# A change to a kernel

A Trainium2 kernel in raw Bass. Each change is traced through the code before it is run; then its result is given, and at the end why.

## The inputs

From the reference program:

~~~python
kernel_name = 'mk_flamingo_gated_d4_seqx_r8_dc3a0c'
~~~

The reference program's inputs, by name, type and shape:

~~~text
x: float32 [8, 128, 128]
ctx_1024: float32 [8, 128, 128]
_lenS2: int32 [8]
mask_BxSxS2_bf0: bool [8, 128, 128]
mask_BxSxS2_ik0: int32 [8, 128, 128]
g_xattn: float32 [4]
g_ffn: float32 [4]
L0_xattn_Wq: float32 [16, 64, 128]
L0_xattn_Wk: float32 [16, 64, 128]
L0_xattn_Wv: float32 [16, 64, 128]
L0_xattn_Wo: float32 [128, 1024]
L0_ffn_w_gate: float32 [512, 128]
L0_ffn_w_up: float32 [512, 128]
L0_ffn_w_down: float32 [128, 512]
L1_xattn_w_q: float32 [128, 128]
L1_xattn_w_k: float32 [128, 128]
L1_xattn_w_v: float32 [128, 128]
L1_xattn_w_o: float32 [128, 128]
L1_xattn_b_o: float32 [128]
L1_ffn_Wg: float32 [128, 8]
L1_ffn_W1: float32 [8, 128, 512]
L1_ffn_b1: float32 [8, 512]
L1_ffn_W2: float32 [8, 512, 128]
L1_ffn_b2: float32 [8, 128]
L2_xattn_W: float32 [128, 128]
L2_xattn_b: float32 [128]
L2_ffn_W_fc: float32 [512, 128]
L2_ffn_ln_w: float32 [512]
L2_ffn_ln_b: float32 [512]
L2_ffn_W_proj: float32 [128, 512]
L3_xattn_w_q: float32 [128, 128]
L3_xattn_b_q: float32 [128]
L3_xattn_w_k: float32 [128, 128]
L3_xattn_b_k: float32 [128]
L3_xattn_w_v: float32 [128, 128]
L3_xattn_b_v: float32 [128]
L3_xattn_w_o: float32 [128, 128]
L3_xattn_b_o: float32 [128]
L3_ffn_norm1_w: float32 [128]
L3_ffn_w1: float32 [512, 128]
L3_ffn_act_scale: float32 [1]
L3_ffn_act_bias: float32 [1]
L3_ffn_norm2_w: float32 [512]
L3_ffn_w2: float32 [128, 512]
~~~

## The kernel

This version passes the check below. Parts that the changes do not touch are left out, as marked.

~~~python
from contextlib import ExitStack
import concourse.bass as bass
from concourse import mybir
F32 = mybir.dt.float32
BF16 = mybir.dt.bfloat16
I32 = mybir.dt.int32
U8 = mybir.dt.uint8
U32 = mybir.dt.uint32
ALU = mybir.AluOpType
ACT = mybir.ActivationFunctionType
AX = mybir.AxisListType
P = 128
B = 8
N = B * P
H = 16
DK0 = 64
DK = P // H
GH = 4
G = H // GH
VW = DK + 1
VW0 = DK0 + 1
F = 512
# ... lines 23 to 35 left out
PACK_FIRST = dict(ident=P, ones=P, causal=P, hmask=GH, bk_3=1, bq_3=1, gates=8, x=N, ctxT=N, wkT_1=P, wkT_3=P, wvT_13=2 * P)
PACK_ATT0 = dict(wkT_0=H * DK0, wqT_0=H * DK0, wvT_0=H * DK0, woT_0=H * DK0)
PACK_REST = dict(kiota=P, utri=P, eiota=NE, piota=1, act_sb=2, lnw_2=FT, wg=NE, lnb_2=FT,
                 wqT_1=P, woT_1=P, wqT_3=P, woT_3=P, woT_2=P, bo_1=P, bo_2=P, bo_3=P)
PACK_FFN = dict(gateT=F, upT=F, downT=F, fcT=F, projT=F, w1T=F, w2T=F, nw1=P, nw2=F)
PACK_CTX = dict(ctx=N, b2T=NE)
PACKS = [PACK_FIRST, PACK_ATT0, PACK_REST, PACK_FFN, PACK_CTX]
ROWS = dict(bv_3=P)
# ... lines 44 to 48 left out
        self.b, self.rep, self.k = b, rep, rep % 2
# ... lines 50 to 53 left out
        self.sem, self.per, self.base = sem, per, base
# ... lines 55 to 67 left out
def walk(eng, plan, stages, before={}, after={}, run=lambda layer, fn, it, *args: fn(it, *args)):
    def stage(layer, s, loop, lag, fn, *args):
        rep = s - lag
# ... lines 71 to 76 left out
    def slot(layer, s, entries, loop=None):
# ... lines 78 to 83 left out
    def single(layer, s, loop=None):
# ... lines 85 to 87 left out
    for what in plan:
        if what[0] == "steps":
            for at in what[1]:
                before.get(at, lambda: None)()
# ... lines 92 to 94 left out
            for at in what[1]:
                after.get(at, lambda: None)()
# ... lines 97 to 105 left out
AT0 = dict(xt=0, k0=0, k1=1, q0=1, q1=1, v0=0, v1=0, ot0=0, ot1=1, y=1, q=1, ot=0)
RED_DONE = len(TERNARY) + 6
EXPERT_BUFS = 5
A0, F0, A1, ROUTE, MOE, A2, F2, A3, F3 = range(9)
# ... lines 110 to 112 left out
PLAN = (steps_of({F0: 4, A1: 8, ROUTE: 12, A0: 0})
        + [("steps", [(MOE, s)]) for s in range(NE + LAG[MOE])]
        + steps_of({A3: 8, A2: 0, F2: 4, F3: 12}))
def build(nc, packs, rows_d, mask0_d, mask1_d, lens_d, experts_d, xrows_d, yrows_d, out_d):
    with ExitStack() as ctx:
        def sb(name, shape, dt=F32):
            return ctx.enter_context(nc.sbuf_tensor(name, shape, dt))
# ... lines 120 to 122 left out
        def events(layer, **per):
            out = {}
            for name, n in per.items():
                key = f"{KIND[layer]}_{name}"
                s, base = shared.get(key) or (sem(key), 0)
# ... lines 128 to 130 left out
        col = {}
        packed = []
        for n, pack in enumerate(PACKS):
# ... lines 134 to 136 left out
            for name, w in pack.items():
                col[name] = tile[:, at:at + w]
                at += w
        x_sb = col["x"].rearrange("p (b d) -> p b d", b=B)
        ctxT = col["ctxT"].rearrange("p (b t) -> p b t", b=B)
        ctx_tok = col["ctx"].rearrange("p (b d) -> p b d", b=B)
        ident = col["ident"]
        ones = col["ones"]
# ... lines 145 to 159 left out
        ones_w = sb("ones_w", [P, 2 * VSTEP - DK])
        zero_b = sb("zero_b", [P, 1], BF16)
        stats = [sb(f"stats{n}", [P, 2, STATS]) for n in range(2)]
        mv = [sb(f"mv{n}", [P, 2, 2]) for n in range(2)]
        stats_h = sb("stats_h", [P, 2, STATS])
        mv_h = sb("mv_h", [P, 2, 2])
        rstd = [sb(f"rstd{n}", [P, 2, 4]) for n in range(2)]
        xn = [sb(f"xn{n}", [P, 2, P]) for n in range(2)]
        xnT = [sb(f"xnT{n}", [P, 2, P]) for n in range(2)]
        kz = sb("kz", [P, 2, 2 * H * DK0])
        kz0 = kz[:, 0, :].rearrange("p (k n) -> p k n", k=2)
        qz = sb("qz", [P, 2, F])
        qT = sb("qT", [P, 2, H * DK0])
        va0 = sb("va0", [P, 2, H, VW0])
        late = va0[:, :, :, :].rearrange("p k h n -> p (k h n)")
        at = 0
        def spare(*shape):
            nonlocal at
            n = 2
            for w in shape:
                n *= w
            view = late[:, at:at + n]
            at += n
            if len(shape) == 1:
                return view.rearrange("p (k n) -> p k n", k=2)
            return view.rearrange("p (k a n) -> p k a n", k=2, a=shape[0])
        for _ in (A2, F2):
            xn.append(spare(P))
            xnT.append(spare(P))
            stats.append(spare(STATS))
            mv.append(spare(2))
            rstd.append(spare(4))
        prob2, probT2, mx2, rden2 = spare(P), spare(P), spare(2), spare(2)
        hid_f2, hT_f2 = qT[:, :, 0:F], qT[:, :, F:2 * F]
# ... lines 194 to 199 stand in the diff
        minus_half = sb("minus_half", [P, 1])[:, 0:1]
        minus_magic = sb("minus_magic", [P, 1])[:, 0:1]
        xm = sb("xm", [P, 2, P])
        xqT = sb("xqT", [P, 2, P], BF16)
        qs = sb("qs", [P, 2, 8])
        hs = sb("hs", [P, 2, 8])
        hid = sb("hid", [P, 2, F])
        hid2 = sb("hid2", [P, 2, F])
        sg = sb("sg", [P, 2, F])
        hqT = sb("hqT", [P, 2, F], BF16)
        tern = {n: sb(f"t_{n}", [P, F], F32 if n in ("fcT", "projT") else BF16) for n in TERNARY}
        tmp_t = sb("tmp_t", [P, 2, F])
        v_parts = {A1: [(0, 4, kz[:, 1, :]), (4, 8, v_hi[:, :])],
                   A3: [(0, 4, v_hi[:, :]), (4, 6, tmp_t[:, :, :].rearrange("p k n -> p (k n)")),
                        (6, 8, kT_1[:, :, :].rearrange("p b t -> p (b t)"))]}
        asum = sb("asum", [P, len(TERNARY)])
        wmean = sb("wmean", [P, len(TERNARY)])
        winv = sb("winv", [P, len(TERNARY)])
        projw = sb("projw", [P, F])
        crow = sb("crow", [P, P])
        xn_all = sb("xn_all", [P, B, P])
        top = sb("top", [P, B, NE])
        topi = sb("topi", [P, B, NE], U32)
        gsum = sb("gsum", [P, B])
        w_tok = sb("w_tok", [P, B, TOPK])
        oh = sb("oh", [P, B, TOPK, NE])
        chosen = sb("chosen", [P, B, NE], BF16)
        before_b = sb("before_b", [P, B, NE], BF16)
        row_of = sb("row_of", [P, B, TOPK], I32)
        expert2 = sb("expert", [P, 2, EXPERT])
        expert = [expert2[:, n, :] for n in range(2)] + [packed[1][:, EXPERT * n:EXPERT * n + EXPERT] for n in range(EXPERT_BUFS - 2)]
        moe_rows = sb("moe_rows", [P, NE * SC * P])
        x_in = moe_rows[:, :].rearrange("p (e n) -> p e n", e=NE)
        k4 = {A1: moe_rows[:, :].rearrange("p (n f) -> p n f", f=F), A3: kz[:, :, :].rearrange("p k (n f) -> p (k n) f", f=F)}
        K4_BUFS = {A1: NE * SC * P // F, A3: B}
# ... lines 235 to 239 left out
        bank = [ctx.enter_context(nc.psum_tensor(f"bank{i}", [P, 512], F32)) for i in range(8)]
        S_BANK, T_BANK, O_BANK, R_BANK = (0, 1), (2, 3), (4, 5), (6, 7)
        KV_BANK = (T_BANK + O_BANK, S_BANK + T_BANK)
# ... lines 243 to 263 left out
        wsum_pe = sem("wsum_pe")
        fold_dve = sem("fold_dve")
        fold_pe = sem("fold_pe")
        crow_clear = sem("crow_clear")
        route_dve = sem("route_dve")
        route_act = sem("route_act")
        att = dict(ln=3, rs=2, xt=1, xt_sb=1, scores=G, shifted=2 * G, probs=G, probsT=G, probsT_sb=G, pv=G, y=1, resid=1)
        ffn = dict(ln=3, rs=2, xt=1, xt_sb=1, ht=1, ht_sb=1, y=1, resid=1)
        E = {
            A0: events(A0, **att, kps=2, k_sb=2, qps=2, q_sb=2, vps=2, v_sb=2, norm=2 * G, ot=2, ot_sb=2),
            F0: events(F0, **ffn, gate=1, up=1, tanh=1, gate_sb=1, up_sb=1, quant=5, hid=7),
            A1: events(A1, **att, q=1, q_sb=G, k4=1, norm=2),
            ROUTE: events(ROUTE, ln=3, rs=2, xt=1, xt_sb=1, logits=1, lg=4, before=1, places=1, row=2),
            MOE: events(MOE, xt=1, xt_sb=1, h=FT, gelu=FT, y=1, yt_sb=1, yb=1, y_sb=2),
            A2: events(A2, sum=2, ln=3, rs=2, xt=1, xt_sb=1, scores=1, shift=2, probs=1, probsT=1, probsT_sb=1, pv=1,
                       norm=2, ot=1, ot_sb=1, y=1, resid=1),
            F2: events(F2, **ffn, up=1, gelu=1, hid=3, rs_hid=2),
            A3: events(A3, **att, q=1, q_sb=G, k4=1, norm=2),
            F3: events(F3, **ffn, quant=8, rq=2, up=1, relu=1, squared=1, biased=1, sumsq=1, hw=1, rh=2, hq=7),
        }
        emptied = {
            (A0, "xt"): ("xt_sb", 1), (A0, "k0"): ("k_sb", 1), (A0, "k1"): ("k_sb", 2), (A0, "q0"): ("q_sb", 1),
            (A0, "q1"): ("q_sb", 2), (A0, "v0"): ("v_sb", 1), (A0, "v1"): ("v_sb", 2), (A0, "ot0"): ("ot_sb", 1),
            (A0, "ot1"): ("ot_sb", 2), (A0, "y"): ("resid", 1),
            (A2, "xt"): ("xt_sb", 1), (A2, "s"): ("probs", 1), (A2, "t"): ("probsT_sb", 1), (A2, "pv"): ("norm", 2),
            (A2, "ot"): ("ot_sb", 1), (A2, "y"): ("resid", 1),
            (F0, "xt"): ("xt_sb", 1), (F0, "gate"): ("gate_sb", 1), (F0, "up"): ("up_sb", 1), (F0, "ht"): ("ht_sb", 1),
            (F0, "y"): ("resid", 1),
            (F3, "xt"): ("xt_sb", 1), (F3, "up"): ("relu", 1), (F3, "ht"): ("ht_sb", 1), (F3, "y"): ("resid", 1),
            (F2, "xt"): ("xt_sb", 1), (F2, "up"): ("gelu", 1), (F2, "ht"): ("ht_sb", 1), (F2, "y"): ("resid", 1),
            (ROUTE, "xt"): ("xt_sb", 1), (ROUTE, "lg"): ("lg", 2), (ROUTE, "places"): ("row", 1),
            (MOE, "xt"): ("xt_sb", 1), (MOE, "y"): ("yt_sb", 1), (MOE, "yb"): ("y_sb", 2),
# ... lines 296 to 302 stand in the diff
            emptied[a, "xt"] = ("xt_sb", 1)
            emptied[a, "q"] = ("q_sb", G)
            emptied[a, "y"] = ("resid", 1)
        for t in range(FT):
            emptied[MOE, f"h{t}"] = ("gelu", t + 1)
        def wait(eng, layer, name, item, j=None):
            if item is not None:
                ev = E[layer][name]
                eng.wait_ge(ev.sem, ev.at(item, j))
        def bank_of_xt(layer):
            return S_BANK[0] if layer == A2 else R_BANK[0]
        def mine_of(layer):
            return slice(P, 2 * P) if layer == A2 else slice(0, P)
        bank_of_up = {F0: T_BANK[1], F2: T_BANK[1], F3: T_BANK[1]}
        bank_of_ht = {F0: T_BANK[1], F2: T_BANK[0], F3: T_BANK[0]}
        bank_of_y = {F0: R_BANK[0], F2: R_BANK[1], F3: R_BANK[1]}
        block = ctx.enter_context(nc.Block())
        @block.sync
        def _(sp):
            end = sum(PACK_FIRST.values()) - 4 * P
            x_at, ctx_at = end - 2 * N, end - N
            def load_first(lo, hi, done):
                sp.dma_start(packed[0][:, lo:hi], packs[0][:, lo:hi]).then_inc(done, 16)
            load_first(0, x_at + 2 * P, loaded[0])
            load_first(ctx_at, ctx_at + 2 * P, ctx_loaded[0])
            def load_att0(n):
                part = slice(H * DK0 * n, H * DK0 * n + H * DK0)
                sp.dma_start(packed[1][:, part], packs[1][:, part]).then_inc(att0_loaded[n], 16)
            load_att0(0)
            load_att0(1)
            sp.dma_start(mask0_u8[:, :, :], mask0_d).then_inc(mask0_loaded, 16)
            load_att0(2)
# ... lines 335 to 376 left out
        def _(pool):
            pool.memset(minus_half, -0.5).then_inc(pool_const, 1)
            for k in range(2):
                pool.memset(va0[:, k, :, DK0:VW0], 1.0).then_inc(cleared, 1)
# ... lines 381 to 384 left out
            pool.memset(ones_w[:, VSTEP - DK:VSTEP], 1.0).then_inc(cleared, 1)
# ... lines 386 to 390 left out
            def masks():
                pool.wait_ge(loaded[2], 16)
                pool.tensor_copy(utrib[:, :], col["utri"]).then_inc(pool_const, 1)
                pool.wait_ge(mask1_loaded, 16)
                pool.tensor_scalar(neg1[:, :, :], mask1_i32[:, :, :], 0.0, NEG, ALU.is_equal, ALU.mult).then_inc(pool_const, 1)
# ... lines 396 to 398 left out
                pool.tensor_scalar(qneg[:, :], lens_f[:, :], col["piota"], NEG, ALU.is_le, ALU.mult).then_inc(pool_const, 1)
                pool.wait_ge(pool_const, 7)
                for b in range(B):
                    pool.tensor_scalar(neg2[:, b, :], col["kiota"], lens_f[:, b:b + 1], qneg[:, b:b + 1], ALU.is_ge,
                                       ALU.mult).then_inc(pool_const, 1)
            def inverse_root(it, layer, name, out, src, scale, eps):
                ev = E[layer][name]
                pool.tensor_scalar(out, src, scale, eps, ALU.mult, ALU.add).then_inc(ev.sem, 1)
# ... lines 407 to 417 left out
            def weigh(it):
                wait(pool, F3, "biased", it)
                wait(pool, F3, "ht", it.back(2))
                pool.tensor_tensor(hid2[:, it.k, :], hid[:, it.k, :], col["nw2"], ALU.mult).then_inc(E[F3]["hw"].sem, 1)
            def mask_keys(it, layer, kT):
                if it.rep == 0:
                    pool.wait_ge(kv_act, 2 if layer == A1 else 6)
                    if layer == A1:
# ... lines 426 to 430 left out
                pool.tensor_tensor(k4[layer][:, it.b % n, :].rearrange("p (h t) -> p h t", h=GH),
                                   kT[:, bass.ds(it.b, 1), :].to_broadcast([P, GH, P]),
                                   col["hmask"].rearrange("p (h a) -> p h a", a=1).to_broadcast([P, GH, P]),
                                   ALU.mult).then_inc(E[layer]["k4"].sem, 1)
# ... lines 435 to 447 left out
                for k in range(2):
                    pool.wait_ge(y_stored[k], 16 * (NE // 2))
                fetch(0)
                fetch(1)
            def fetch_ahead(it):
                if it.rep + 2 < B:
                    fetch(it.rep + 2)
            stages = {
                A0: [[], [(0, rs, A0), None], [], [None]],
                F0: [[], [None, (0, rs, F0), None, None, None, None], [], []],
                A1: [[(0, rs, A1)], [], [(0, mask_keys, A1, kT_1)], []],
                ROUTE: [[None, (0, rs, ROUTE)], [], [(2, scatter), None, None, None], [None]],
                A2: [[], [], [(0, rs, A2), None], [(0, fetch_ahead)]],
                F2: [[None], [(0, rs, F2), None], [], [None, (1, rs_hid), None]],
                A3: [[(0, rs, A3), None], [], [(0, mask_keys, A3, kT_3)], []],
                F3: [[None, (0, rs, F3), (0, rms, 'quant', 1, qs, P, 'rq'), None, None],
                     [None],
                     [None, None, None, None],
                     [(1, weigh), None, None, (1, rms, 'sumsq', 1, hs, F, 'rh')]],
            }
            def clear_v3():
                pool.wait_ge(tern_dve, 3 * len(TERNARY))
                wait(pool, A1, "k4", Item(B - 1, B - 1))
                for _, _, part in v_parts[A3][1:]:
                    pool.memset(part, 0.0).then_inc(v3_clear, 1)
            walk(pool, PLAN, stages, before={(A0, 1): clear_rows, (A2, 0): first_fetches}, after={(A0, 1): masks, (A1, B - 1): clear_v3})
        @block.scalar
        def _(act):
            def evac(dst, src, layer, name, **kw):
                act.activation(dst, src, ACT.Identity if kw else ACT.Copy, **kw).then_inc(E[layer][name].sem, 1)
            def xt_sb(it, layer):
                wait(act, layer, "xt", it)
# ... lines 480 to 487 stand in the diff
            def k_sb(it, c):
                wait(act, A0, "kps", it, c + 1)
                evac(kz0[:, it.k, 512 * c:512 * c + 512], bank[R_BANK[AT0[f"k{c}"]]][:, :], A0, "k_sb")
            def q_sb0(it, c):
                wait(act, A0, "qps", it, c + 1)
                evac(qT[:, it.k, 512 * c:512 * c + 512], bank[R_BANK[AT0[f"q{c}"]]][:, :], A0, "q_sb")
            def q_sb(it, layer):
# ... lines 495 to 501 stand in the diff
                evac(oT[:, it.k, mine_of(layer)], bank[R_BANK[0]][:, 0:P], layer, "ot_sb")
            def exps2(it):
                wait(act, A2, "scores", it)
                wait(act, A2, "shift", it)
                act.activation(prob2[:, it.k, :], bank[S_BANK[1]][:, 0:P], ACT.Exp, bias=mx2[:, it.k, 1:2],
                               scale=float(P) ** -0.5, accum_out=rden2[:, it.k, 1:2]).then_inc(E[A2]["probs"].sem, 1)
            def probsT_sb2(it):
                wait(act, A2, "probsT", it)
                evac(probT2[:, it.k, :], bank[O_BANK[it.k]][:, 0:P], A2, "probsT_sb")
            def xq_sb(it, layer):
                wait(act, layer, "xt", it)
                evac(xqT[:, it.k, :], bank[R_BANK[0]][:, 0:P], layer, "xt_sb", bias=minus_magic)
            def hq_sb(it, layer):
                wait(act, layer, "ht", it)
                evac(hqT[:, it.k, :], bank[bank_of_ht[layer]][:, :], layer, "ht_sb", bias=minus_magic)
            def half_gate(it):
                wait(act, F0, "gate", it)
                wait(act, F0, "quant", it)
                wait(act, F0, "hid", it.back(2))
                act.activation(sg[:, it.k, :], bank[T_BANK[0]][:, :], ACT.Tanh, scale=qs[:, it.k, 3:4]
                               ).then_inc(E[F0]["tanh"].sem, 1)
                evac(hid[:, it.k, :], bank[T_BANK[0]][:, :], F0, "gate_sb", scale=qs[:, it.k, 3:4])
            def up_sb(it):
                wait(act, F0, "up", it)
                wait(act, F0, "ht", it.back(2))
                evac(hid2[:, it.k, :], bank[bank_of_up[F0]][:, :], F0, "up_sb", scale=qs[:, it.k, 4:5])
            def relu3(it):
                k = it.k
                wait(act, F3, "up", it)
                wait(act, F3, "quant", it)
                act.activation(sg[:, k, :], bank[bank_of_up[F3]][:, :], ACT.Relu, scale=qs[:, k, 3:4]
                               ).then_inc(E[F3]["relu"].sem, 1)
                wait(act, F3, "relu", it)
                act.activation(sg[:, k, :], sg[:, k, :], ACT.Square).then_inc(E[F3]["squared"].sem, 1)
            def hid3(it):
# ... lines 537 to 539 left out
                act.activation(hid[:, k, :], sg[:, k, :], ACT.Identity, bias=col["act_sb"][:, 1:2],
                               scale=col["act_sb"][:, 0:1]).then_inc(E[F3]["biased"].sem, 1)
# ... lines 542 to 551 left out
            def gelu_e(it):
                wait(act, MOE, "y", it.back(2))
                for t in range(FT):
                    wait(act, MOE, "h", it, t + 1)
                    act.activation(hT[:, it.k, t, :], bank[t][:, 0:SLOT], ACT.Gelu_apprx_tanh,
                                   bias=expert[it.b % EXPERT_BUFS][:, F + t:F + t + 1]).then_inc(E[MOE]["gelu"].sem, 1)
            def yt_sb(it):
# ... lines 559 to 562 left out
                evac(yT[:, it.k, :], bank[O_BANK[it.k]][:, 0:SLOT], MOE, "yt_sb", bias=col["b2T"][:, it.b:it.b + 1])
            def kv_sb(n, c):
                kT, layer = ((kT_1, A1), (kT_3, A3))[n]
                kw = dict(bias=col["bk_3"]) if n else {}
                half = slice(4 * (c % 2), 4 * (c % 2) + 4)
                act.wait_ge(kv_pe, 4 * n + c + 1)
                if c < 2:
                    act.activation(kT[:, half, :].rearrange("p b t -> p (b t)"), bank[KV_BANK[n][c]][:, :],
                                   ACT.Identity if kw else ACT.Copy, **kw).then_inc(kv_act, 1)
                else:
                    if n and c == 3:
                        act.wait_ge(v3_clear, 2)
                    for lo, hi, part in v_parts[layer]:
                        if half.start <= lo < half.stop:
                            ins = act.activation(part.rearrange("p (b h n) -> p b h n", b=hi - lo, h=H)[:, :, :, 0:DK],
                                                 bank[KV_BANK[n][c]][:, P * (lo % 4):P * (lo % 4 + hi - lo)].rearrange(
                                                     "p (b h n) -> p b h n", b=hi - lo, h=H), ACT.Copy)
                    ins.then_inc(kv_act, 1)
# ... lines 581 to 583 left out
            def prepare():
                act.wait_ge(loaded[0], 16)
                act.activation(tanh_g[:, :], col["gates"], ACT.Tanh).then_inc(gates_ready, 1)
# ... lines 587 to 592 left out
            def route_exp():
                act.wait_ge(route_dve, 1)
                act.activation(w_tok[:, :, :], w_tok[:, :, :], ACT.Exp).then_inc(route_act, 1)
# ... lines 596 to 602 left out
            stages = {
# ... lines 604 to 608 left out
                A1: [[None, (2, exps, A1, 3)],
                     [(2, probsT_sb, A1, 2), None, (1, exps, A1, 0), (2, probsT_sb, A1, 3), None],
                     [(1, exps, A1, 1), (1, probsT_sb, A1, 0), (0, xt_sb, A1)],
                     [None, None, (1, exps, A1, 2), (1, probsT_sb, A1, 1), (0, q_sb, A1)]],
# ... lines 613 to 616 left out
                A3: [[(2, probsT_sb, A3, 1), (2, exps, A3, 3), None, (2, probsT_sb, A3, 2)],
                     [None, (1, exps, A3, 0), (2, probsT_sb, A3, 3), None],
                     [None, (1, exps, A3, 1), (1, probsT_sb, A3, 0), (0, xt_sb, A3)],
                     [(1, exps, A3, 2), (0, q_sb, A3)]],
# ... lines 621 to 626 left out
        def _(pe):
            def before_in_bank(layer, piece, b):
                mine = bank_of(layer, piece, b)
                here = order.index((layer, piece, b))
                return next((p for p in reversed(order[:here]) if bank_of(*p) == mine), None)
            def claim(it, layer, piece):
# ... lines 633 to 636 left out
                name, j = emptied[pl, pp]
                if pl != layer:
# ... lines 639 to 643 left out
                    name, j = emptied[pl, pp]
                    assert pl == layer and E[layer][name].at(Item(pb, pb), j) > 0
                wait(pe, layer, name, Item(it.b + (pb - it.rep), pb), j)
            def bank_of(layer, piece, b):
# ... lines 648 to 650 left out
                if layer in (A0, A1, A3):
                    if piece[0] == "s":
                        return S_BANK[int(piece[1]) % 2]
# ... lines 654 to 658 left out
                if layer == A2:
                    return {"xt": S_BANK[0], "ot": 6, "y": 7, "s": S_BANK[1], "t": O_BANK[k], "pv": O_BANK[k]}[piece]
# ... lines 661 to 669 left out
            def row_scores0(it, c):
                for a in range(2):
# ... lines 672 to 675 left out
                    pe.matmul(bank[S_BANK[a]][:, :].rearrange("p (h t) -> p h t", h=GH), identb[:, :],
                              neg0[:, bass.ds(it.b, 1), :].to_broadcast([P, GH, P]), start=True, stop=False)
                wait(pe, A0, "q_sb", it, 1 + c)
                wait(pe, A0, "k_sb", it, 1 + c)
                for t in range(4):
                    cols = slice(512 * c + P * t, 512 * c + P * t + P)
                    for a in range(2):
                        rows = slice(64 * a, 64 * a + 64)
                        mm_ = pe.matmul(bank[S_BANK[a]][:, P * t:P * t + P], qT[rows, it.k, cols], kz0[rows, it.k, cols],
# ... lines 685 to 687 left out
            def scores(it, layer, g):
                claim(it, layer, f"s{g}")
                out = bank[S_BANK[g % 2]]
                neg = {A1: neg1, A3: None}[layer]
                if neg is not None:
                    if g == 0 and it.rep == 0:
                        pe.wait_ge(pool_const, 5)
                    pe.matmul(out[:, :].rearrange("p (h t) -> p h t", h=GH), identb[:, :],
                              neg[:, bass.ds(it.b, 1), :].to_broadcast([P, GH, P]), start=True, stop=False)
# ... lines 697 to 701 left out
            def probsT(it, layer, g):
                wait(pe, layer, "probs", it, g + 1)
# ... lines 704 to 706 left out
                for j in range(GH):
                    mm_ = pe.transpose(bank[T_BANK[g % 2]][:, P * j:P * j + P], prob[:, g % 2, P * j:P * j + P], ident)
                mm_.then_inc(E[layer]["probsT"].sem, 1)
            def pv(it, layer, g):
# ... lines 711 to 716 left out
                elif g == 0:
                    claim(it, layer, "pv0")
                    if it.rep == 0 and layer == A1:
# ... lines 720 to 723 left out
                for j in range(GH):
                    h = GH * g + j
# ... lines 726 to 729 left out
                    else:
                        lo, part = next((lo, part) for lo, hi, part in v_parts[layer] if lo <= it.b < hi)
                        at = VSTEP * (H * (it.b - lo) + h) - DK * g
                        mm_ = pe.matmul(bank[O_BANK[it.k]][VSTEP * j:VSTEP * j + VSTEP, 0:P], part[:, at:at + VSTEP],
                                        probT[:, g % 2, P * j:P * j + P], start=False, stop=False)
                if layer != A0:
                    at = VSTEP - DK - DK * g
                    for j in range(GH):
# ... lines 738 to 740 left out
            def proj0(it, which, c):
# ... lines 742 to 750 left out
                if which == "v":
                    mm_ = pe.matmul(out[:, :], ctxT[:, it.b, :], col["wvT_0"][:, 512 * c:512 * c + 512], start=True, stop=True)
                else:
                    w = col["wkT_0" if which == "k" else "wqT_0"]
# ... lines 755 to 767 left out
            def y0(it):
# ... lines 769 to 773 left out
                for t in range(8):
                    mm_ = pe.matmul(out, oT[:, it.k, P * t:P * t + P], col["woT_0"][:, P * t:P * t + P],
                                    start=(t == 0), stop=(t == 7))
                mm_.then_inc(E[A0]["y"].sem, 1)
            def q(it, layer):
                wait(pe, layer, "xt_sb", it)
                claim(it, layer, "q")
                pe.matmul(bank[R_BANK[1]][:, 0:P], col["wqT_1" if layer == A1 else "wqT_3"], xnT[0][:, it.k, :],
# ... lines 782 to 786 left out
            def y(it, layer):
                n = {A1: 1, A2: 2, A3: 3}[layer]
                claim(it, layer, "y")
                out = bank[R_BANK[1]][:, 0:P]
                pe.matmul(out, ones, col[f"bo_{n}"], start=True, stop=False)
                wait(pe, layer, "ot_sb" if layer == A2 else "norm", it)
                pe.matmul(out, oT[:, it.k, mine_of(layer)], col[f"woT_{n}"], start=False, stop=True).then_inc(E[layer]["y"].sem, 1)
            def scores2(it):
# ... lines 795 to 798 left out
                out = bank[S_BANK[1]][:, 0:P].rearrange("p (a n) -> p a n", a=1)
# ... lines 800 to 802 left out
            def probsT2(it):
                wait(pe, A2, "probs", it)
                claim(it, A2, "t")
                pe.transpose(bank[O_BANK[it.k]][:, 0:P], prob2[:, it.k, :], ident).then_inc(E[A2]["probsT"].sem, 1)
# ... lines 807 to 837 left out
            def logits(it):
                wait(pe, ROUTE, "xt_sb", it)
                claim(it, ROUTE, "lg")
                pe.matmul(bank[T_BANK[1]][:, 0:NE], xnT[1][:, it.k, :], col["wg"], start=True, stop=True
# ... lines 842 to 873 left out
            def kv(n, c):
                first = 4 * (c % 2)
                out = bank[KV_BANK[n][c]]
                if c < 2:
                    mm_ = pe.matmul(out[:, :], col["wkT_3" if n else "wkT_1"],
                                    ctxT[:, first:first + 4, :].rearrange("p b t -> p (b t)"), start=True, stop=True)
                else:
# ... lines 881 to 883 left out
                    for b in range(4):
                        mm_ = pe.matmul(out[:, P * b:P * b + P], ctxT[:, first + b, :], col["wvT_13"][:, P * n:P * n + P],
                                        start=not n, stop=(not n or b == 3))
                mm_.then_inc(kv_pe, 1)
            def kv3():
                last = Item(B - 1, B - 1)
                for c in range(4):
                    if c < 2:
                        wait(pe, A1, "shifted", last)
                    else:
                        wait(pe, A1, "probsT_sb", last)
# ... lines 895 to 917 left out
            def fold():
                pe.wait_ge(tern_dve, 3 * len(TERNARY))
                wait(pe, MOE, "y_sb", Item(NE - 1, NE - 1))
                for t in range(FT):
                    mm_ = pe.matmul(bank[R_BANK[1]][0:1, 0:P], col["lnb_2"][:, t:t + 1], tern["projT"][:, P * t:P * t + P],
                                    start=(t == 0), stop=(t == FT - 1))
                mm_.then_inc(fold_pe, 1)
            def attention(layer):
                return [
                    [(1, scores, layer, 0), (2, probsT, layer, 2), (2, pv, layer, 1), (3, ot, layer)],
                    [(1, scores, layer, 1), (2, probsT, layer, 3), (2, pv, layer, 2), (3, y, layer)],
                    [(1, scores, layer, 2), (1, probsT, layer, 0), (2, pv, layer, 3), (0, xt, layer)],
                    [(1, scores, layer, 3), (1, probsT, layer, 1), (0, q, layer), (1, pv, layer, 0)]]
            stages = {
                A0: [[(1, row_scores0, 0), (3, ot0, 1), (2, probsT, A0, 2), None, None, (2, pv, A0, 1), (1, early_kv, 2), None, None, (0, proj0, 'k', 0)],
                     [(2, probsT, A0, 3), (0, proj0, 'k', 1), (3, y0), (0, xt, A0), (2, pv, A0, 2), (2, ot0, 0), (1, early_kv, 3)],
                     [(1, row_scores0, 1), None, (1, probsT, A0, 0), (0, proj0, 'v', 0), (2, pv, A0, 3), (0, proj0, 'q', 0)],
                     [(1, probsT, A0, 1), None, (0, proj0, 'v', 1), (0, proj0, 'q', 1), (1, pv, A0, 0), (0, early_kv, 1), (0, early_kv, 0)]],
# ... lines 936 to 939 left out
                A1: [[(1, scores, A1, 0), (2, probsT, A1, 2), (2, pv, A1, 1)],
                     [(1, scores, A1, 1), (2, probsT, A1, 3), None, (3, y, A1), (2, pv, A1, 2)],
                     [(1, scores, A1, 2), (1, probsT, A1, 0), (2, pv, A1, 3), None, (0, xt, A1)],
                     [(1, scores, A1, 3), None, (1, probsT, A1, 1), (0, q, A1), (1, pv, A1, 0)]],
# ... lines 944 to 953 left out
                A3: [[(2, probsT, A3, 2), (2, pv, A3, 1), None, None, None],
                     [(1, scores, A3, 1), (2, probsT, A3, 3), (2, pv, A3, 2), None, (3, y, A3), (0, xt, A3)],
                     [(1, scores, A3, 2), (1, probsT, A3, 0), (2, pv, A3, 3), (1, probsT, A3, 1)],
                     [(0, q, A3), (1, scores, A3, 3), (1, pv, A3, 0), (0, scores, A3, 0)]],
# ... lines 958 to 962 left out
            def piece_name(layer, fn, args):
                if fn is xt:
                    return "xt"
                if fn in (scores, probsT, pv):
                    return {scores: "s", probsT: "t", pv: "pv"}[fn] + str(args[1])
# ... lines 968 to 993 left out
        def _(dve):
            def chain(layer, name, it, start=0):
                ev = E[layer][name]
                count = [start]
                def do(ins, hold=True):
                    ins.then_inc(ev.sem, 1)
                    count[0] += 1
                    yield
                    if hold:
                        dve.wait_ge(ev.sem, ev.at(it, count[0]))
# ... lines 1004 to 1006 left out
            PREVIOUS = {A1: A0, ROUTE: F0, A3: A1, F3: ROUTE}
            BEFORE = {F0: A0, A1: F0, ROUTE: A1, A2: ROUTE, F2: A2, A3: F2, F3: A3}
            def ln_stats(it, layer):
# ... lines 1010 to 1017 left out
                z = SIDE[layer]
                yield from do(dve.bn_stats(stats[z][:, it.k, :], xs(it)))
                yield from do(dve.bn_aggr(mv[z][:, it.k, :], stats[z][:, it.k, :]), hold=False)
            def ln(it, layer):
                k = it.k
                wait(dve, layer, "rs", it)
                if it.rep >= 2:
                    wait(dve, layer, "xt", it.back(2))
                elif layer in PREVIOUS:
                    last = Item(B - 2 + k, B - 2 + k)
                    wait(dve, PREVIOUS[layer], "xt", last)
                do = chain(layer, "ln", it, 2)
                z = SIDE[layer]
                out = xn_all[:, it.b:it.b + 1, :] if layer == ROUTE else xn[z][:, k:k + 1, :]
                yield from do(dve.tensor_scalar(out, xs(it), mv[z][:, k, 0:1], rstd[z][:, k, 0:1], ALU.subtract, ALU.mult),
                   hold=layer in (F0, F3))
            def resid(it, layer):
                n = {A0: 0, A1: 1, A2: 2, A3: 3, F2: 6}[layer]
                if layer == A0 and it.rep == 0:
                    dve.wait_ge(gates_ready, 1)
                wait(dve, layer, "y", it)
                out = bank[bank_of_y.get(layer, R_BANK[1])][:, 0:P].rearrange("p (a n) -> p a n", a=1)
                dve.scalar_tensor_tensor(xs(it), out, tanh_g[:, n:n + 1], xs(it), ALU.mult, ALU.add
                                         ).then_inc(E[layer]["resid"].sem, 1)
            def resid_q(it, layer):
                wait(dve, layer, "y", it)
                scale = hs[:, it.k, 7:8]
                out = bank[bank_of_y[layer]][:, 0:P].rearrange("p (a n) -> p a n", a=1)
                dve.scalar_tensor_tensor(xs(it), out, scale, xs(it), ALU.mult, ALU.add).then_inc(E[layer]["resid"].sem, 1)
            def shifted(it, layer, g):
                src = bank[S_BANK[g % 2]][:, :].rearrange("p (h t) -> p h t", h=GH)
                m = mx[:, g % 2, :]
# ... lines 1050 to 1055 stand in the diff
                                     m.rearrange("p (h a) -> p h a", a=1).to_broadcast([P, GH, P]), ALU.subtract),
                   hold=False)
            def v_sb(it, c):
                if it.rep == 0 and c == 0:
                    dve.wait_ge(cleared, 2)
                wait(dve, A0, "vps", it, c + 1)
                wait(dve, A0, "pv", it.back(2), 2 * c + 2)
                dve.tensor_copy(va0[:, it.k, 8 * c:8 * c + 8, 0:DK0], bank[R_BANK[AT0[f"v{c}"]]][:, :].rearrange(
                    "p (h n) -> p h n", h=8)).then_inc(E[A0]["v_sb"].sem, 1)
            def ot_sb0(it, c):
                wait(dve, A0, "ot", it, c + 1)
                if c == 0:
                    wait(dve, A0, "y", it.back(2))
                dve.tensor_copy(oT[:, it.k, 512 * c:512 * c + 512], bank[R_BANK[AT0[f"ot{c}"]]][:, :]).then_inc(E[A0]["ot_sb"].sem, 1)
            def norm0(it, g):
                src = bank[O_BANK[g % 2]][:, 0:GH * VW0].rearrange("p (h n) -> p h n", h=GH)
                wait(dve, A0, "pv", it, g + 1)
                do = chain(A0, "norm", it, 2 * g)
                r = rden[:, it.k, GH * g:GH * g + GH].rearrange("p (h a) -> p h a", a=1)
                yield from do(dve.reciprocal(r, src[:, :, DK0:VW0]))
                if g == 0:
                    wait(dve, A0, "ot", it.back(2))
                half = o_n[:, it.k, 512 * (g // 2):512 * (g // 2) + 512].rearrange("p (h a n) -> p h a n", h=GH, a=2)
                yield from do(dve.tensor_tensor(half[:, :, g % 2, :], src[:, :, 0:DK0], r.to_broadcast([P, GH, DK0]), ALU.mult), hold=False)
            def norm(it, layer):
                wait(dve, layer, "pv", it)
                do = chain(layer, "norm", it)
                yield from do(dve.reciprocal(o_n[:, it.k, 0:P], bank[O_BANK[it.k]][:, P:2 * P]))
                yield from do(dve.tensor_tensor(oT[:, it.k, 0:P], bank[O_BANK[it.k]][:, 0:P], o_n[:, it.k, 0:P], ALU.mult),
                   hold=False)
            def shift2(it):
                wait(dve, A2, "scores", it)
                wait(dve, A2, "probs", it.back(2))
                do = chain(A2, "shift", it)
                yield from do(dve.tensor_reduce(mx2[:, it.k, 0:1], bank[S_BANK[1]][:, 0:P], AX.X, ALU.max))
                yield from do(dve.tensor_scalar(mx2[:, it.k, 1:2], mx2[:, it.k, 0:1], -float(P) ** -0.5, None, ALU.mult), hold=False)
            def norm2(it):
                wait(dve, A2, "pv", it)
                wait(dve, A2, "probs", it)
# ... lines 1095 to 1097 left out
                yield from do(dve.tensor_scalar(o_n[:, it.k, P:2 * P], bank[O_BANK[it.k]][:, 0:P], rden2[:, it.k, 0:1], None, ALU.mult),
                   hold=False)
            def quant0(it):
# ... lines 1101 to 1106 left out
                yield from do(dve.tensor_scalar(qs[:, k, 1:2], qs[:, k, 0:1], 1e-5, 1.0 / 127.0, ALU.max, ALU.mult))
                yield from do(dve.reciprocal(qs[:, k, 2:3], qs[:, k, 1:2]))
                yield from do(dve.tensor_scalar(qs[:, k, 3:5], wmean[:, 0:2], qs[:, k, 1:2], None, ALU.mult))
                wait(dve, F0, "xt", it.back(2))
                yield from do(dve.tensor_scalar(xm[:, k, :], xn[1][:, k, :], qs[:, k, 2:3], MAGIC, ALU.mult, ALU.add))
            def hid0(it):
# ... lines 1113 to 1115 left out
                yield from do(dve.scalar_tensor_tensor(hid[:, k, :], sg[:, k, :], 1.0, hid[:, k, :], ALU.add, ALU.mult))
                yield from do(dve.tensor_tensor(hid[:, k, :], hid[:, k, :], hid2[:, k, :], ALU.mult))
                yield from do(dve.tensor_reduce(hs[:, k, 0:1], hid[:, k, :], AX.X, ALU.max, apply_absolute_value=True))
                yield from do(dve.tensor_scalar(hs[:, k, 1:2], hs[:, k, 0:1], 1e-5, 1.0 / 127.0, ALU.max, ALU.mult))
                yield from do(dve.reciprocal(hs[:, k, 2:3], hs[:, k, 1:2]))
                yield from do(dve.tensor_scalar(hs[:, k, 7:8], hs[:, k, 1:2], wmean[:, 2:3], tanh_g[:, 4:5], ALU.mult, ALU.mult))
                yield from do(dve.tensor_scalar(hid2[:, k, :], hid[:, k, :], hs[:, k, 2:3], MAGIC, ALU.mult, ALU.add))
            def rms_quant(do, v, wm, xw):
                yield from do(dve.tensor_scalar(v[:, 5:6], v[:, 1:2], v[:, 4:5], 1e-5, ALU.mult, ALU.max))
                yield from do(dve.reciprocal(v[:, 6:7], v[:, 5:6]))
                yield from do(dve.tensor_scalar(v[:, 6:7], v[:, 6:7], v[:, 4:5], 127.0, ALU.mult, ALU.mult))
                yield from do(dve.tensor_scalar(xw, xw, v[:, 6:7], MAGIC, ALU.mult, ALU.add))
                yield from do(dve.tensor_scalar(v[:, 3:4], v[:, 5:6], wm, 1.0 / 127.0, ALU.mult, ALU.mult))
            def quant3(it):
# ... lines 1130 to 1133 left out
                yield from do(dve.tensor_tensor_reduce(xm[:, k, :], xn[1][:, k, :], xn[1][:, k, :], 1.0, 0.0, ALU.mult, ALU.add, qs[:, k, 0:1]))
                yield from do(dve.tensor_tensor(xm[:, k, :], xn[1][:, k, :], col["nw1"], ALU.mult))
# ... lines 1136 to 1144 left out
            def hq3(it):
# ... lines 1146 to 1151 left out
                yield from do(dve.tensor_scalar(hs[:, k, 7:8], hs[:, k, 3:4], tanh_g[:, 7:8], None, ALU.mult))
            def hid2_stats(it):
# ... lines 1154 to 1157 left out
                yield from do(dve.bn_aggr(mv_h[:, k, :], stats_h[:, k, :]), hold=False)
            def hid2_ln(it):
# ... lines 1160 to 1162 left out
                yield from do(dve.tensor_scalar(hid_f2[:, k, :], hid_f2[:, k, :], mv_h[:, k, 0:1], rstd[SIDE[F2]][:, k, 1:2], ALU.subtract, ALU.mult),
                   hold=False)
            def choose(it):
# ... lines 1166 to 1171 left out
                eiota = col["eiota"].rearrange("p (k e) -> p k e", k=1).to_broadcast([P, TOPK, NE])
# ... lines 1173 to 1175 left out
                if b == 0:
                    dve.tensor_scalar(before_b[:, 0, :], col["eiota"], float(REGION // P), None, ALU.mult
                                      ).then_inc(E[ROUTE]["before"].sem, 1)
# ... lines 1179 to 1181 left out
                                      ).then_inc(E[ROUTE]["before"].sem, 1)
            def row_numbers(it):
# ... lines 1184 to 1186 left out
                yield from do(dve.tensor_tensor(oh[:, it.b, :, :], oh[:, it.b, :, :], got, ALU.mult))
                yield from do(dve.tensor_reduce(row_of[:, it.b, :], oh[:, it.b, :, :], AX.X, ALU.max), hold=False)
            def weigh_experts():
                first = top[:, :, 0:1].to_broadcast([P, B, TOPK])
                rt.do(dve.tensor_tensor(w_tok[:, :, :], top[:, :, 0:TOPK], first, ALU.subtract), hold=False)
                for k in range(2):
                    rt.do(dve.memset(y_out[:, k, P * (SC - 1):P * SC], 0.0), hold=False)
            def share_experts():
# ... lines 1195 to 1197 left out
                rt.do(dve.tensor_tensor(w_tok[:, :, :], w_tok[:, :, :], gsum[:, :].rearrange("p (b k) -> p b k", k=1
                                        ).to_broadcast([P, B, TOPK]), ALU.mult))
                rt.do(dve.tensor_scalar(w_tok[:, :, :], w_tok[:, :, :], tanh_g[:, 5:6], None, ALU.mult))
# ... lines 1201 to 1210 left out
            def moe_sum(it):
                dve.wait_ge(y_fetched[it.b], 16 * TOPK)
                do = chain(A2, "sum", it)
                for j in range(TOPK):
                    yield from do(dve.scalar_tensor_tensor(x_sb[:, it.b, :], y_got[:, it.b, j, :], w_tok[:, it.b, j:j + 1],
                                                           x_sb[:, it.b, :], ALU.mult, ALU.add))
# ... lines 1217 to 1219 left out
            class Count:
                def __init__(self, s):
                    self.s, self.n = s, 0
                def do(self, ins, hold=True):
                    ins.then_inc(self.s, 1)
                    self.n += 1
                    if hold:
                        dve.wait_ge(self.s, self.n)
            rt = Count(route_dve)
            sums, ternary = Count(wsum_dve), Count(tern_dve)
            def weights(it):
                for n in {1: range(0, 4), 2: range(4, 7)}.get(it.rep, ()):
                    dve.wait_ge(loaded[3], 16)
                    sums.do(dve.tensor_reduce(asum[:, n:n + 1], col[TERNARY[n]], AX.X, ALU.add, apply_absolute_value=True),
                            hold=False)
                    yield
                for n in {3: range(0, 3), 4: [3], 5: [4], 6: [5], 7: [6]}.get(it.rep, ()):
                    t = tmp_t[:, n % 2, :]
                    ternary.do(dve.tensor_scalar(t, col[TERNARY[n]], winv[:, n:n + 1], -1.0, ALU.mult, ALU.max), hold=False)
                    yield
                    dve.wait_ge(tern_dve, ternary.n)
                    ternary.do(dve.tensor_scalar(t, t, 1.0, MAGIC, ALU.min, ALU.add), hold=False)
                    yield
                    dve.wait_ge(tern_dve, ternary.n)
                    ternary.do(dve.tensor_scalar(tern[TERNARY[n]][:, :], t, MAGIC, None, ALU.subtract), hold=False)
                    yield
            def neg_mask(it):
                if it.rep == 0:
                    dve.wait_ge(mask0_loaded, 16)
                    dve.scalar_tensor_tensor(neg0[:, :, :], mask0_u8[:, :, :], NEG,
                                             col["causal"].rearrange("p (a t) -> p a t", a=1).to_broadcast([P, B, P]),
                                             ALU.mult, ALU.min).then_inc(prep_dve, 1)
            def means():
                dve.wait_ge(wsum_pe, 1)
                sums.do(dve.tensor_scalar(wmean[:, :], bank[R_BANK[0]][:, 0:len(TERNARY)], 1.0 / (P * F), None, ALU.mult))
                sums.do(dve.tensor_scalar(wmean[:, 0:3], wmean[:, 0:3], 1e-5, None, ALU.max), hold=False)
                sums.do(dve.tensor_scalar(wmean[:, 3:5], wmean[:, 3:5], 1e-6, None, ALU.add), hold=False)
                sums.do(dve.tensor_scalar(wmean[:, 5:7], wmean[:, 5:7], 1e-5, None, ALU.max))
                sums.do(dve.reciprocal(winv[:, :], wmean[:, :]))
                sums.do(dve.tensor_scalar(wmean[:, 0:1], wmean[:, 0:1], 0.5, None, ALU.mult))
                assert sums.n == RED_DONE
            def fold():
                fd = Count(fold_dve)
                dve.wait_ge(tern_dve, 3 * len(TERNARY))
                for t in range(FT):
                    fd.do(dve.tensor_scalar(projw[:, P * t:P * t + P], tern["projT"][:, P * t:P * t + P],
                                            col["lnw_2"][:, t:t + 1], None, ALU.mult), hold=False)
                dve.wait_ge(fold_pe, 1)
                dve.wait_ge(crow_clear, 1)
                fd.do(dve.tensor_copy(crow[0:1, :], bank[R_BANK[1]][0:1, 0:P]), hold=False)
# ... lines 1270 to 1275 left out
            def attention(layer):
                return [
                    [[(1, shifted, layer, 0), (0, ln_stats, layer)]],
                    [[(1, shifted, layer, 1), (0, ln, layer)], (3, resid, layer)],
                    [(1, shifted, layer, 2)],
                    [[(1, shifted, layer, 3), (2, norm, layer)]]]
            stages = {
                A0: [[None, [(1, shifted, A0, 0), (0, ln_stats, A0)], (3, ot_sb0, 1), (2, norm0, 1)],
                     [None, [(1, shifted, A0, 1), (0, ln, A0), (0, weights)], (0, neg_mask), (3, resid, A0), (2, norm0, 2), (2, ot_sb0, 0)],
                     [None, (1, shifted, A0, 2), None, (0, v_sb, 0)],
                     [(1, shifted, A0, 3), (0, v_sb, 1), (2, norm0, 3), (1, norm0, 0), None]],
                F0: [[(2, resid_q, F0), (0, ln_stats, F0)], [[(1, hid0), (0, ln_quant, F0)]], [], []],
                A1: [[[(0, ln_stats, A1), (1, shifted, A1, 0)]],
                     [(0, ln, A1), (1, shifted, A1, 1)],
                     [None, None, (1, shifted, A1, 2), (3, resid, A1), None, None, (2, norm, A1)],
                     [(1, shifted, A1, 3), None]],
# ... lines 1292 to 1298 left out
                A3: [[None, (2, shifted, A3, 3), (0, ln_stats, A3)],
                     [(1, shifted, A3, 0), (0, ln, A3), (1, shifted, A3, 1), None],
                     [(3, resid, A3), None, (1, shifted, A3, 2)],
                     [None, (2, norm, A3)]],
# ... lines 1303 to 1313 left out
def kernel(**inputs):
# ... lines 1315 to 1320 left out
    def heads_T(w):
        return w.transpose(2, 0, 1).reshape(P, H * DK0)
# ... lines 1323 to 1328 left out
    def by_slot(w):
        return w.reshape(G, GH, DK, P).swapaxes(0, 1).reshape(P, P)
    def everywhere(v):
        return np.broadcast_to(v.reshape(1, -1), (P, v.size))
    cols = dict(
# ... lines 1334 to 1337 left out
        hmask=(part[:, None] % (GH * DK) // DK == np.arange(GH)[None]).astype(f),
        bk_3=a["L3_xattn_b_k"], bq_3=a["L3_xattn_b_q"],
# ... lines 1340 to 1355 left out
    row = dict(bv_3=a["L3_xattn_b_v"])
# ... lines 1357 to 1372 left out
~~~

## The check

Each version is built for the chip and then run in the instruction-level simulator with its race detector on. The run must end, and the outputs must be finite and agree with the reference within bounds. A version can fail by a data race, a semaphore race, a deadlock, NaN or inf, wrong values, a read of memory that it has not written, or a refusal by the build. The simulator fills memory that was never written with NaN and refuses most reads of bytes that still belong to an earlier tile.

## Change 1, to the kernel above

~~~diff
--- before.py
+++ after.py
@@ -194,6 +194,9 @@
         prob = sb("prob", [P, 2, F])
         probT = sb("probT", [P, 2, F])
         mx = sb("mx", [P, 2, GH])
+        mxn = sb("mxn", [P, 2, GH])
+        FOLDED = {A1: (0, 1, 2, 3)}
+        GAIN = {A0: float(DK0) ** -0.5, A1: 1.0, A3: float(DK) ** -0.5}
         rden = sb("rden", [P, 2, H])
         o_n = sb("o_n", [P, 2, H * DK0])
         oT = sb("oT", [P, 2, H * DK0])
@@ -296,7 +299,7 @@
         }
         for a in (A0, A1, A3):
             for g in range(G):
-                emptied[a, f"s{g}"] = ("shifted", 2 * g + 2)
+                emptied[a, f"s{g}"] = ("probs", g + 1) if g in FOLDED.get(a, ()) else ("shifted", 2 * g + 2)
                 emptied[a, f"t{g}"] = ("probsT_sb", g + 1)
                 emptied[a, f"pv{g}"] = ("norm", 2 * g + 2 if a == A0 else 2)
         for a in (A1, A3):
@@ -480,8 +483,16 @@
                 evac(xnT[SIDE[layer]][:, it.k, :], bank[bank_of_xt(layer)][:, 0:P], layer, "xt_sb")
             def exps(it, layer, g):
                 wait(act, layer, "shifted", it, 2 * g + 2)
+                if g in FOLDED.get(layer, ()):
+                    if g >= 2 or it.rep >= 1:
+                        wait(act, layer, "probsT", it, g - 1)
+                    for j in range(GH):
+                        ins = act.activation(prob[:, g % 2, P * j:P * j + P], bank[S_BANK[g % 2]][:, P * j:P * j + P], ACT.Exp,
+                                             scale=GAIN[layer], bias=mxn[:, g % 2, j:j + 1])
+                    ins.then_inc(E[layer]["probs"].sem, 1)
+                    return
                 act.activation(prob[:, g % 2, :], prob[:, g % 2, :], ACT.Exp,
-                               scale=float(DK0 if layer == A0 else DK) ** -0.5).then_inc(E[layer]["probs"].sem, 1)
+                               scale=GAIN[layer]).then_inc(E[layer]["probs"].sem, 1)
             def probsT_sb(it, layer, g):
                 wait(act, layer, "probsT", it, g + 1)
                 evac(probT[:, g % 2, :], bank[T_BANK[g % 2]][:, :], layer, "probsT_sb")
@@ -495,7 +506,7 @@
                 wait(act, layer, "q", it)
                 for g in range(G):
                     mine = slice(GH * DK * g, GH * DK * g + GH * DK)
-                    kw = dict(bias=col["bq_3"][mine]) if layer == A3 else {}
+                    kw = dict(bias=col["bq_3"][mine]) if layer == A3 else dict(scale=float(DK) ** -0.5)
                     evac(qz[mine, it.k, P * g:P * g + P], bank[R_BANK[1]][mine, 0:P], layer, "q_sb", **kw)
             def ot_sb(it, layer):
                 wait(act, layer, "ot", it)
@@ -1050,6 +1061,11 @@
                 wait(dve, layer, "scores", it, 2 * (g // 2) + 2 if layer == A0 else g + 1)
                 do = chain(layer, "shifted", it, 2 * g)
                 yield from do(dve.tensor_reduce(m, src, AX.X, ALU.max))
+                if g in FOLDED.get(layer, ()):
+                    if g >= 2 or it.rep >= 1:
+                        wait(dve, layer, "probs", it, g - 1)
+                    yield from do(dve.tensor_scalar(mxn[:, g % 2, :], m, -GAIN[layer], None, ALU.mult), hold=False)
+                    return
                 if g >= 2 or it.rep >= 1:
                     wait(dve, layer, "probsT", it, g - 1)
                 yield from do(dve.tensor_tensor(prob[:, g % 2, :].rearrange("p (h t) -> p h t", h=GH), src,
~~~

### Trace

1. Hunks in order.
 - Hunk 1 adds SBUF `mxn` [P, 2, GH] (32 B a partition), `FOLDED` (A1, all four groups) and `GAIN`.
 - Hunk 2 changes `emptied[A1, "s{g}"]` from `("shifted", 2g+2)` to `("probs", g+1)`.
 - Hunk 3 makes `exps` for A1 read `S_BANK[g % 2]` on ScalarE, as four activations of 128 columns with bias `mxn[:, g % 2, j:j+1]`, and wait on `probsT`.
 - Hunk 4 makes `q_sb` for A1 evacuate with scale DK^-0.5.
 - Hunk 5 makes `shifted` for A1 write `mxn` in place of `prob`, waiting on `probs` in place of `probsT`.

2. Names and space. `FOLDED` and `GAIN` are set before the `emptied` loop and before the closures that read them. `mxn` grows by 32 B; the full sum cannot be formed from the printed lines.

3. Legality. A [128,1] fp32 pointer bias with an immediate scale is what the Trainium skill describes for ACTIVATE, and ScalarE may read PSUM. `tensor_scalar(mxn[:, g % 2, :], m, -GAIN[layer], None, ALU.mult)` is [P,4] to [P,4], the form used by `shift2`. `evac` with `kw` picks Identity, already used with only `scale` in `half_gate`. These operands are legal.

4. Values. `q_sb` multiplies q by 8^-0.5, so the A1 scores arrive scaled, and `GAIN[A1]` is 1.0. `mx` is taken from those same scaled scores and `mxn` is its negative, so exp(s - max) results. The mask term NEG is no longer shrunk by 8^-0.5, which only pushes masked columns lower. Head j covers columns 128j to 128j+127 in both the reduce view "p (h t)" and the activation slices; four heads cover all 512. A3 keeps its bias and its gain, and A0 its gain. The arithmetic agrees.

5. Counts of `shifted`. Per g there is one increment from the reduce and one from `tensor_scalar`, then `return`. Four groups give 8, which equals `shifted=2 * G`. `exps` waits for 2g+2, the `tensor_scalar`. The reduce is held, so `m` is landed before it is read on the same engine.

6. Reuse of `mxn`. Does group 2 overwrite slot 0 while group 0's exps still read it? DVE waits `probs`, j = g-1 = 1, which is `exps` 0. For g=0 at rep 1, j=-1 is count 4-1=3, the previous item's `exps` 2, same slot. For g=1, j=0 is count 4, the previous `exps` 3. Rep 0 with g<2 has no earlier reader. Only the last of four activations increments, but ScalarE is strict FIFO by the Trainium skill, and `kv_sb` already signals two activations with one increment. This reuse is guarded.

7. Reuse of `prob`. `exps` waits `probsT` at g-1: g=2 waits count 1 (transpose of g=0); g=0 of rep 1 waits count 3 (previous g=2). At rep 0 with g<2 there is no such wait, and A0 also uses `prob`. Does A0's item 7 still read it? The old DVE `tensor_tensor` wrote the same bytes at that same program place, after `wait(dve, layer, "scores", ...)`, with no `probsT` wait either. The new ScalarE write waits for the `tensor_scalar` that stands there, so every order that reached the old write reaches the new one.

8. Reuse of the S banks inside A1. `scores` 2 overwrites bank 0 after group 0. Its claim reads `emptied[A1, "s0"]`, now `probs` 1, so the ScalarE read is finished; the DVE reduce precedes it through `shifted`. `scores` 0 of the next item claims `probs` 3, `scores` 1 claims `probs` 4. No bank is written under a read here.

9. Other users of the S banks. `kv3` writes banks 0 and 1 for c = 0, 1 after only `wait(pe, A1, "shifted", last)`. That once meant the PSUM read was over; now `exps` 2 and 3 of item 7 read the banks after it. Is that a race? For c = 2 the same function waits `probsT_sb` of the last item, which needs PE's own transpose of group 3. For that wait to end, `probsT(A1, 3)` of item 7 must already stand earlier in the PE queue. That function begins with `wait(pe, layer, "probs", it, g + 1)`, i.e. `probs` 4 of item 7, the increment after the last bank read. The place where `kv3` is called is left out, but as printed it is a plain function with no yield before c = 2, so PE has passed that wait before c = 0. The stale wait is covered by an earlier one on the same queue.

10. A2, MOE and A3 claims on those banks take the preceding piece from `emptied`, so if A1 is the predecessor they get `probs`. The body of `claim` is partly left out.

11. Deadlock, PE against ScalarE. PE slot 2 runs `scores` 2 (needs `exps` 0, ScalarE slot 1), then `probsT` 0, which already needed `exps` 0. Slot 3: `scores` 3 needs `exps` 1 (ScalarE slot 2), and `probsT` 1 needs it two places later. Slot 0: `scores` 0 needs `exps` 2 of the previous item, as `probsT` 2 next to it does. Slot 1: `scores` 1 needs `exps` 3 (ScalarE slot 0), as `probsT` 3 does. The new waits come at most two places earlier than existing ones. Entries of F0 and ROUTE on PE and ScalarE are left out.

12. Deadlock, the rest. DVE's `probs` wait is weaker than its former `probsT` wait, since the transpose itself needed that `probs`. The `probsT` wait of `exps` was formerly reached through `shifted`: `exps` 1 needs `probsT` 3 of the previous item, in PE slot 1, whose own need is `exps` 3 in ScalarE slot 0. First trip (rep 0) skips these for g<2; the last trip, item 7, adds no later A1 scores. No cycle appears.

13. Semaphores. `probs` is still incremented once per group, by ScalarE in its unchanged order, and the added waits are thresholds on increments of one engine. `q_sb` is still incremented G times, once per group, by the function of that name.

14. Later writers of `prob`. A3's first DVE write lost DVE's A1 `probsT` waits. A3's scores follow `kv3` data, which follows A1's last `probsT_sb`, and DVE waits for those scores. The order holds.

15. Weighing. No fault was followed to a failure. The riskiest new access is ScalarE's read of banks 0 and 1 for item 7 against `kv3`; `wait(pe, layer, "probs", it, g + 1)` in the last `probsT` closes it. The remaining doubt is unprinted slots and claims. The version is expected to pass.

Verdict before the run: it passes the check (chance of passing: 82 in 100).

### Result

The version passed the check. It also gave the right result on a Trainium2 chip.

## Why change 1 passed

A near version produced NaN or inf:

~~~text
NonfiniteError: dt.float32@bank0_set:[[512, 128], [1, 128]]_acted has 16384 nonfinite elements, 100%
~~~

From that version to this one:

~~~diff
--- before.py
+++ after.py
@@ -197,4 +197,5 @@
         mxn = sb("mxn", [P, 2, GH])
         FOLDED = {A1: (0, 1, 2, 3)}
+        GAIN = {A0: float(DK0) ** -0.5, A1: 1.0, A3: float(DK) ** -0.5}
         rden = sb("rden", [P, 2, H])
         o_n = sb("o_n", [P, 2, H * DK0])
@@ -488,9 +489,9 @@
                     for j in range(GH):
                         ins = act.activation(prob[:, g % 2, P * j:P * j + P], bank[S_BANK[g % 2]][:, P * j:P * j + P], ACT.Exp,
-                                             scale=float(DK) ** -0.5, bias=mxn[:, g % 2, j:j + 1])
+                                             scale=GAIN[layer], bias=mxn[:, g % 2, j:j + 1])
                     ins.then_inc(E[layer]["probs"].sem, 1)
                     return
                 act.activation(prob[:, g % 2, :], prob[:, g % 2, :], ACT.Exp,
-                               scale=float(DK0 if layer == A0 else DK) ** -0.5).then_inc(E[layer]["probs"].sem, 1)
+                               scale=GAIN[layer]).then_inc(E[layer]["probs"].sem, 1)
             def probsT_sb(it, layer, g):
                 wait(act, layer, "probsT", it, g + 1)
@@ -506,5 +507,5 @@
                 for g in range(G):
                     mine = slice(GH * DK * g, GH * DK * g + GH * DK)
-                    kw = dict(bias=col["bq_3"][mine]) if layer == A3 else {}
+                    kw = dict(bias=col["bq_3"][mine]) if layer == A3 else dict(scale=float(DK) ** -0.5)
                     evac(qz[mine, it.k, P * g:P * g + P], bank[R_BANK[1]][mine, 0:P], layer, "q_sb", **kw)
             def ot_sb(it, layer):
@@ -1064,5 +1065,5 @@
                     if g >= 2 or it.rep >= 1:
                         wait(dve, layer, "probs", it, g - 1)
-                    yield from do(dve.tensor_scalar(mxn[:, g % 2, :], m, -float(DK) ** -0.5, None, ALU.mult), hold=False)
+                    yield from do(dve.tensor_scalar(mxn[:, g % 2, :], m, -GAIN[layer], None, ALU.mult), hold=False)
                     return
                 if g >= 2 or it.rep >= 1:
~~~

A1 now subtracts the row maximum inside ScalarE, as `scale * in + bias`. The easiest place to break is a row in which every key is masked. There each score, and so `m`, sits at about `NEG`, and softmax needs the difference to be exactly 0.

The old path subtracted first and scaled afterwards, so equal values cancelled exactly. The near version used `scale=float(DK) ** -0.5` with `mxn` made from `-float(DK) ** -0.5`. That factor is 8 to the power -0.5, not a power of two. DVE rounds its product when it stores `mxn`, while by the Trainium skill ScalarE applies scale and bias as one multiply-add with a single rounding. For a very large `NEG` the leftover rounding error is far from 0, and exp of a positive leftover overflows.

The message fits: a 128 by 128 activation result from bank 0 (one head block) is 100% nonfinite, 16384 elements. A block masked throughout is the likely case; `NEG` and the mask data are not printed.

The passing version puts the factor into q with `dict(scale=float(DK) ** -0.5)` and sets `GAIN` to 1.0 for A1. Multiplying by 1.0 or -1.0 rounds nothing, so a score equal to its maximum gives exactly 0. The rule comes from the code's arithmetic and that page. The near version on a chip: not run.

The trace in hindsight. The forecast was right, but the trace did not see the risk that the near version hit. Step 4 decided the values with "so exp(s - max) results", without asking whether the product and the stored bias cancel at the size of `NEG`.

Step 4 also says the unshrunk mask "only pushes masked columns lower". In a fully masked row the maximum is masked too, so the difference must be 0; it holds because `GAIN[A1]` is 1.0.

The recounted numbers stand: 8 `shifted` increments, `probs` counts 3 and 4 at rep 1, five hunks. The run reports no race or deadlock, which settles steps 9 and 11 for the simulator. Steps 9, 10 and 11 rested partly on left-out lines: the call of `kv3`, the body of `claim`, and the F0 and ROUTE entries.

To carry over. When a max subtraction moves into an activation's scale and bias, check that a fully masked row still cancels to exactly 0: a scale that is not a power of two and is rounded into the bias separately can leave an error in proportion to the mask constant.
